# A change to a kernel

A Trainium2 kernel in raw Bass. Each change is traced through the code before it is run; then its result is given, and at the end why.

## The kernel

This version passes the check below. Parts that the changes do not touch are left out, as marked.

~~~python
from contextlib import ExitStack
import concourse.bass as bass
from concourse import mybir
F32 = mybir.dt.float32
BF16 = mybir.dt.bfloat16
I32 = mybir.dt.int32
U8 = mybir.dt.uint8
ALU = mybir.AluOpType
ACT = mybir.ActivationFunctionType
AX = mybir.AxisListType
P = 128
def bass_xattn_moe_twice(nc, x, ctx_in, bias, attn_mask, mask, pad_mask,
                         w0, b0, w_router, wi, wo, w1, b1, gate_w, gate_b, expert_w, expert_b, out):
    B, S, D = x.shape
    H, J = bias.shape[1], bias.shape[3]
    DK = D // H
    NE, _, F = wi.shape
    NG = gate_w.shape[0]
    CAP = 64
    NT = S // P
    FC = F // P
    HJ = H * J
    NC = -(-HJ // P)
    HJP = NC * P
# ... lines 25 to 35 left out
    MASKED = -1e30
    LAYERS = 2
    ROUTE0, ROUTE1 = 18, 24
    ctx = ExitStack()
    with ctx:
        def sb(name, shape, dt=F32):
            return ctx.enter_context(nc.sbuf_tensor(name, shape, dt))
# ... lines 43 to 46 left out
        X = sb("X", [P, B, NT, D])
        ident = sb("ident", [P, P])
# ... lines 49 to 57 left out
        W = sb("W", [P, 8, D])
        WT = sb("WT", [P, 8, D])
# ... lines 60 to 63 left out
        ctxR = sb("ctxR", [P, HJP])
# ... lines 65 to 73 left out
        BI = [sb(f"BI{g}", [P, H, 2, J]) for g in range(2)]
        MI = [sb(f"MI{g}", [P, 2, J], I32) for g in range(2)]
        MN = [sb(f"MN{g}", [P, 2, J], BF16) for g in range(2)]
# ... lines 77 to 84 left out
        a_st = sb("a_st", [P, NT, 6])
        a_mv = sb("a_mv", [P, NT, 2])
        a_ve = sb("a_ve", [P, NT])
        a_rs = sb("a_rs", [P, NT])
        a_xn = sb("a_xn", [P, NT, D])
        a_xT = sb("a_xT", [P, S])
        qT = sb("qT", [P, S])
        xr = sb("xr", [P, NT, D])
# ... lines 93 to 100 stand in the diff
        f_rs = sb("f_rs", [P, NT])
        f_xn = sb("f_xn", [P, NT, D])
        f_xT = sb("f_xT", [P, S])
        xh = sb("xh", [P, NT, D], BF16)
        xm = sb("xm", [P, NT, D], BF16)
        xl = sb("xl", [P, NT, D], BF16)
        r_m = sb("r_m", [P, NT])
# ... lines 108 to 117 left out
        r_c = sb("r_c", [P, NT, 2, NE])
        prio = sb("prio", [P, NT, NE])
        Dm = sb("Dm", [P, NT, NE, CAP], BF16)
# ... lines 121 to 127 stand in the diff
        acc = sb("acc", [P, NT, D])
        xres = acc
        bvb = a_xn[:, 0:LAYERS, :]
        SP3 = bank("SP3", [P, 3, 512])
        TB = [bank(f"TB{n}", [P, 512]) for n in range(2)]
        MB = bank("MB", [P, 512])
        HBK = bank("HBK", [P, 512])
        EBK = bank("EBK", [P, 512])
# ... lines 136 to 144 left out
        def static_first(run):
            return isinstance(run, int) and run == 0
        def wait_alone(eng, *waits):
            held = [(q, v if isinstance(v, int) else eng.to_reg(v)) for q, v in waits]
            eng.wait_ge(s["c_idn"], 1)
            for q, v in held:
                eng.wait_ge(q, v)
        def sl(t, run):
            return t[:, bass.ds(run, 1)]
# ... lines 154 to 196 left out
        def _(pool):
# ... lines 198 to 243 left out
            def rstd(aggr, mv, ve, rs, okv, okr, run):
                wait_alone(pool, (s[aggr], NT * (run + 1)))
                g.tensor_scalar(ve[:], mv[:, :, 1], EPS, None, ALU.add).then_inc(s[okv], 1)
                pool.wait_ge(s[okv], run + 1)
                g.tensor_tensor(rs[:], ve[:], half[:], ALU.pow).then_inc(s[okr], 1)
            def a_rstd(a):
                rstd("a_aggr", a_mv, a_ve, a_rs, "a_veps", "a_rstd", a)
            def f_rstd(f):
                rstd("f_aggr", f_mv, f_ve, f_rs, "f_veps", "f_rstd", f)
            def residual_bias(a, layer):
                if layer == 0:
                    pool.wait_ge(s["ld_x"], 16 * B)
# ... lines 256 to 273 stand in the diff
                                headmask[:].unsqueeze(2).broadcast_to([P, H, J]), ALU.mult).then_inc(s["k_kb1"], 1)
            def take_values(a):
                if static_first(a):
                    pool.wait_ge(s["k_vb"], 2 * B)
                else:
                    pool.wait_ge(s["pv"], NT * a)
                g.tensor_tensor(vals[:], sl(VB, a).rearrange("p o k (h d) -> p (o k) h d", h=HQ), rowmask[:],
                                ALU.mult).then_inc(s["a_vals"], 1)
            def shift(a, i):
                pool.wait_ge(s["rowmax"], NT * a + i + 1)
                S3 = SC[i % 2][:, 0:HJ].rearrange("p (h j) -> p h j", h=H)
                g.tensor_tensor(S3, S3, mx[i % 2][:].unsqueeze(2).broadcast_to([P, H, J]), ALU.subtract)\
                    .then_inc(s["shifted"], 1)
            def mask_attn(a):
                b = a - B
                if not static_first(b):
                    pool.wait_ge(s["added"], 2 * NT * a)
                g.tensor_tensor(amp[:], am[:], sl(padn, b).broadcast_to([P, NT, J]), ALU.add)\
                    .then_inc(s["ampok"], 1)
            def split_x(f):
                wait_alone(pool, (s["f_xnok"], NT * (f + 1)), *([] if static_first(f) else [(s["m_disp"], 2 * f)]))
                base = 4 * f
                g.tensor_copy(xh[:], f_xn[:]).then_inc(s["m_split"], 1)
                pool.wait_ge(s["m_split"], base + 1)
                g.tensor_tensor(xres[:], f_xn[:], xh[:], ALU.subtract).then_inc(s["m_split"], 1)
                wait_alone(pool, (s["m_split"], base + 2))
                g.tensor_copy(xm[:], xres[:]).then_inc(s["m_split"], 1)
                pool.wait_ge(s["m_split"], base + 3)
                g.tensor_tensor(xl[:], xres[:], xm[:], ALU.subtract).then_inc(s["m_split"], 1)
            def combine_weights(f, i):
                if static_first(f) and i == 0:
                    pool.wait_ge(s["k_v"], B)
                pool.wait_ge(s["m_D"], 2 * f + i // 2 + 1)
                if i >= 2 or not static_first(f):
                    pool.wait_ge(s["m_CT"], NT * f + i - 1)
# ... lines 309 to 353 stand in the diff
            act.wait_ge(s["k_ctxT"], 1)
            sc.copy(ctxT[:].rearrange("p b j -> p (b j)"), MB[:, 0:B * J]).then_inc(s["k_ctxTs"], 1)
            for n in range(2):
                act.wait_ge(s["k_w"], n + 1)
                sc.copy(WT[:, 4 * n:4 * n + 4, :].rearrange("p n d -> p (n d)"), [HBK, EBK][n][:])\
# ... lines 359 to 372 left out
            def softmax_exp(a, i):
                act.wait_ge(s["shifted"], NT * a + i + 1)
                sc.activation(SC[i % 2][:, 0:HJ], SC[i % 2][:, 0:HJ], ACT.Exp).then_inc(s["probs"], 1)
            def copy_PT(a, i):
                t = NT * a + i
                for n, (c0, c1) in enumerate(((0, 4), (4, 8), (8, NC))):
                    act.wait_ge(s["trE"], 3 * t + n + 1)
                    if n == 0 and not static_first(a if i == 0 else 1):
                        act.wait_ge(s["pv"], t)
                    sc.copy(PT[:, c0:c1, :].rearrange("p c t -> p (c t)"),
                            TB[n % 2][:, 0:(c1 - c0) * P]).then_inc(s["PTs"], 1)
            def route_exp(route, per, k, ok, ne, run):
                act.wait_ge(s[route], per * run + k)
                sc.activation(r_e[:, :, 0:ne], r_l[:, :, 0:ne], ACT.Exp).then_inc(s[ok], 1)
            def copy_ein(f, g):
# ... lines 388 to 400 stand in the diff
                sc.copy(eo[:, k].rearrange("p g d -> p (g d)"), EBK[:, 0:2 * D]).then_inc(s["m_eos"], 1)
# ... lines 402 to 462 stand in the diff
            pe.wait_ge(s["c_idn"], 1)
            pe.wait_ge(s["ld_ctx"], 16)
            for b in range(B):
                last = te.transpose(MB[:, b * J:(b + 1) * J], ctxn[:, b, :], ident[0:J, 0:J])
            last.then_inc(s["k_ctxT"], 1)
            pe.wait_ge(s["ld_w"], 16 * 8)
            for n in range(8):
                last = te.transpose([HBK, EBK][n // 4][:, (n % 4) * D:(n % 4 + 1) * D], W[:, n, :], ident[:])
# ... lines 471 to 483 left out
            def values(b):
# ... lines 485 to 490 left out
                for c in range(NC):
# ... lines 492 to 494 left out
                    last = te.matmul(o, ctxR[:, c * P:(c + 1) * P],
                                     wv[:, :, 32 * q0:32 * (q0 + len(ks))].rearrange("p l (k x) -> p l k x", x=32),
                                     start=True, stop=True)
                last.then_inc(s["k_v"], 1)
            values(0)
            with pe.Fori(1, B) as b:
# ... lines 501 to 503 left out
            pe.wait_ge(s["k_idb"], 1)
            def a_xTr(a):
# ... lines 506 to 512 stand in the diff
                pe.wait_ge(s["a_xTs"], a + 1)
                te.matmul(MB[:], WT[:, 4 * layer, :], a_xT[:], start=True, stop=True).then_inc(s["a_qok"], 1)
            def attn_scores(a, i, layer):
                t = NT * a + i
                g, r = i // 2, i % 2
                if i == 0:
                    pe.wait_ge(s["a_qTs"], a + 1)
# ... lines 520 to 524 left out
                for n, (h0, h1) in enumerate(BANKS):
# ... lines 526 to 529 left out
                    if layer == 0:
                        last = te.matmul(SP3[:, n, 0:(h1 - h0) * J], identb[:],
# ... lines 532 to 535 left out
            def turn_probs(a, i, n, c0, c1):
# ... lines 537 to 539 left out
                if n == 0 and not static_first(a if i == 0 else 1):
                    pe.wait_ge(s["PTs"], 3 * t)
                if n == 2:
                    pe.wait_ge(s["PTs"], 3 * t + 1)
                for c in range(c0, c1):
# ... lines 545 to 556 stand in the diff
                            q, c = BLOCKS[k]
                            mine = [j for j in range(NB) if BLOCKS[j][0] == q]
                            w = (vals, rowmask)[m][:, k].rearrange("p h d -> p (h d)")
                            last = te.matmul(MB[32 * q:32 * (q + 1), m * P:(m + 1) * P], w, PT[:, c, :],
                                             start=(k == mine[0]), stop=(k == mine[-1]))
# ... lines 562 to 578 stand in the diff
                pe.wait_ge(s["f_xTs"], f + 1)
                if static_first(f):
                    pe.wait_ge(s["ld_moe"], 48)
                for i in range(NT):
                    last = te.matmul(MB[:, i * NE:(i + 1) * NE], f_xT[:, i * P:(i + 1) * P], wr_s[:],
                                     start=True, stop=True)
# ... lines 585 to 596 stand in the diff
                        te.matmul(o, second[:], oh[:, t1].rearrange("p k e -> p (k e)"),
                                  start=False, stop=False, skip_group_check=True)
                        te.matmul(o[:, NE:], ones[:], oh[:, t0, 0, :], start=False, stop=False,
                                  skip_group_check=True)
                        last = te.matmul(o[:, NE:], ones[:], oh[:, t1, 0, :], start=False, stop=True,
                                         skip_group_check=True)
# ... lines 603 to 610 stand in the diff
                    for part in (xh, xm, xl):
                        last = te.matmul([HBK, EBK][g][:], part[:, i, :], Dm[:, i].rearrange("p e c -> p (e c)"),
# ... lines 613 to 629 stand in the diff
                else:
                    pe.wait_ge(s["m_hs"], NE * f + e)
                for c in range(FC):
                    last = te.matmul(HBK[:, c * P:(c + 1) * P], wi_s[:, e, c * P:(c + 1) * P],
                                     ein[:, e].rearrange("p g c -> p (g c)"), start=True, stop=True)
                last.then_inc(s["m_h"], 1)
            def down(f, k):
                pe.wait_ge(s["m_hs"], NE * f + 2 * k + 2)
                if k > 0:
                    pe.wait_ge(s["m_eos"], NE // 2 * f + k)
# ... lines 640 to 646 stand in the diff
                pe.wait_ge(s["m_eos"], NE // 2 * (f + 1))
                for i in (2 * n, 2 * n + 1):
                    for k in range(NE // 2):
                        last = te.matmul(HBK[:, i * D:(i + 1) * D], CT[:, i, k, :], eo[:, k, i // 2, :],
                                         start=(k == 0), stop=(k == NE // 2 - 1))
                if n == 1:
                    last.then_inc(s["m_comb"], 1)
            def logits1(f):
# ... lines 655 to 658 left out
                for i in range(NT):
                    last = te.matmul(MB[:, i * NG:(i + 1) * NG], f_xT[:, i * P:(i + 1) * P], gwT[:],
                                     start=True, stop=True)
                last.then_inc(s["n_logits"], 1)
            def expert_bias(f):
                m = f - B
# ... lines 665 to 670 stand in the diff
                    .then_inc(s["n_cwT"], 1)
                pe.wait_ge(s["n_cwTs"], m + 1)
                te.matmul(EBK[:], cwT[:], eb_s[:].rearrange("k i d -> k (i d)"), start=True, stop=True)\
                    .then_inc(s["n_bias"], 1)
            def experts(f, i):
                m = f - B
# ... lines 677 to 780 stand in the diff
            dve.wait_ge(s["c_ok"], 14)
            def block_kv(b):
                if static_first(b):
# ... lines 784 to 786 left out
                v.tensor_copy(ctxR[:, 0:HJ].rearrange("p (h j) -> p h j", h=H),
                              sl(ctxT, b).broadcast_to([P, H, J])).then_inc(s["k_rep"], 1)
# ... lines 789 to 806 left out
            for n in range(LAYERS):
                v.tensor_tensor(bo[:, n, :], bo[:, n, :], MB[:, n * D:(n + 1) * D], ALU.add).then_inc(s["k_bos"], 1)
            block_kv(0)
            with dve.Fori(1, B) as b:
# ... lines 811 to 842 stand in the diff
                    .then_inc(s["a_qTs"], 1)
            def softmax_max(a, i, layer):
# ... lines 845 to 847 left out
                if layer == 0 and r == 0:
                    dve.wait_ge(s[f"biasok{g}"], 32 * (a + 1))
# ... lines 850 to 853 left out
                for n, (h0, h1, k) in enumerate(((0, 2 * HB, 2), (2 * HB, H, 1))):
# ... lines 855 to 858 left out
                    i0 = SP3[:, 2 * n:2 * n + k, 0:hh * J].rearrange("p k (h j) -> p k h j", h=hh)
                    if layer == 0:
                        i1 = BI[g][:, h0:h1, r, :].rearrange("p (k h) j -> p k h j", k=k)
                    else:
                        i1 = amp[:, i:i + 1, :].unsqueeze(1).broadcast_to(shape)
                    v.tensor_tensor(o, i0, i1, ALU.add).then_inc(s["added"], 1)
                dve.wait_ge(s["added"], 2 * t + 2)
                S3 = S_[:, 0:HJ].rearrange("p (h j) -> p h j", h=H)
                v.tensor_reduce(mx[i % 2][:], S3, AX.X, ALU.max).then_inc(s["rowmax"], 1)
# ... lines 868 to 882 stand in the diff
                rk = rank[:, 0:ne].unsqueeze(1).broadcast_to(nb)
                bc = lambda z: z[:].unsqueeze(2).broadcast_to(nb)
                step(v.tensor_reduce(r_m[:], lg, AX.X, ALU.max))
                step(v.tensor_tensor(l_, lg, bc(r_m), ALU.subtract))
                dve.wait_ge(s[exp_ok], run + 1)
                step(v.tensor_reduce(r_s[:], e_, AX.X, ALU.add))
                step(v.reciprocal(r_r[:], r_s[:]))
# ... lines 890 to 905 left out
            def route0(f, st):
                dve.wait_ge(s["m_logits"], f + 1)
                top2(st, NE, oh[:, :, 0, :], oh[:, :, 1, :], 0,
# ... lines 909 to 915 stand in the diff
                    shape = [P, 2 * NE, CAP]
                    v.tensor_tensor(Dm[:, 2 * g:2 * g + 2].rearrange("p i e c -> p (i e) c"),
                                    iota1[:].unsqueeze(1).broadcast_to(shape),
                                    prio[:, 2 * g:2 * g + 2, :].rearrange("p i e -> p (i e)").unsqueeze(2)
                                    .broadcast_to(shape), ALU.is_equal).then_inc(s["m_D"], 1)
            def add_mixture(f):
                dve.wait_ge(s["m_comb"], f + 1)
                xo = sl(X, f).rearrange("p o i d -> p (o i d)")
                v.tensor_tensor(xo, xo, HBK[:], ALU.add).then_inc(s["m_out"], 1)
            def route1(f):
                m = f - B
                st = Steps("n_route", ROUTE1 * m)
# ... lines 928 to 948 left out
            def weigh_experts(f, i):
                m = f - B
                for e in range(NE):
                    n = e // 4
                    if e % 4 == 0:
                        dve.wait_ge(s["n_eo"], 2 * NT * m + 2 * i + n + 1)
                    ins = v.scalar_tensor_tensor(acc[:, i, :], [HBK, EBK][n][:, (e % 4) * D:(e % 4 + 1) * D],
                                                 cw[:, i, e:e + 1], acc[:, i, :], ALU.mult, ALU.add)
                    if e % 4 == 3:
                        ins.then_inc(s["n_used"], 1)
                        dve.wait_ge(s["n_used"], 2 * NT * m + 2 * i + n + 1)
# ... lines 960 to 1022 stand in the diff
        'L1_xattn_Wq', 'L1_xattn_bq', 'L1_xattn_Wk', 'L1_xattn_bk', 'L1_xattn_Wv', 'L1_xattn_bv',
# ... lines 1024 to 1046 left out
~~~

## The check

Each version is built for the chip and then run in the instruction-level simulator with its race detector on. The run must end, and the outputs must be finite and agree with the reference within bounds. A version can fail by a data race, a semaphore race, a deadlock, NaN or inf, wrong values, a read of memory that it has not written, or a refusal by the build. The simulator fills memory that was never written with NaN and refuses most reads of bytes that still belong to an earlier tile.

## Change 1, to the kernel above

~~~diff
--- before.py
+++ after.py
@@ -93,8 +93,7 @@
         SC = [sb(f"SC{n}", [P, HJP]) for n in range(2)]
         mx = [sb(f"mx{n}", [P, H]) for n in range(2)]
         PT = sb("PT", [P, NC, P])
-        rc = sb("rc", [P, P])
-        oT = sb("oT", [P, P])
+        rc, oT = (ctxR[:, HJP - 2 * P:HJP - P], ctxR[:, HJP - P:HJP])
         f_st = sb("f_st", [P, NT, 6])
         f_mv = sb("f_mv", [P, NT, 2])
         f_ve = sb("f_ve", [P, NT])
@@ -121,7 +120,7 @@
         Cm = ctxR[:, 0:2 * NE * CAP].rearrange("p (n e c) -> p n e c", n=2, e=NE)
         CT = sb("CT", [P, NT, NE // 2, P])
         ein = sb("ein", [P, NE, 2, CAP])
-        hT = [sb(f"hT{n}", [P, FC, 2, CAP]) for n in range(2)]
+        hT = [sb(f"hT{n}", [P, FC, 2, CAP]) for n in range(4)]
         eo = W[:].rearrange("p (k g) d -> p k g d", g=2)
         cw = sb("cw", [P, NT, NE])
         cwT = sb("cwT", [NT * NE, P])
@@ -256,18 +255,17 @@
                     if static_first(a):
                         pool.wait_ge(s["k_bos"], LAYERS)
                 else:
-                    pool.wait_ge(s["m_out"], a - B + 1)
+                    pool.wait_ge(s["m_out"], a - B + 2)
                 if not static_first(a):
                     pool.wait_ge(s["resid"], NT * a)
                 xin = sl(X, a - B * layer).rearrange("p o i d -> p (o i) d")
                 g.tensor_tensor(xr[:], xin, bo[:, layer:layer + 1, :].broadcast_to([P, NT, D]),
                                 ALU.add).then_inc(s["a_xrok"], 1)
-            def mask_out(a):
-                for gi in range(2):
-                    wait_alone(pool, (s[f"biasok{gi}"], 32 * (a + 1)),
-                               *([] if static_first(a) else [(s["scores"], 2 * NT * a)]))
-                    g.tensor_scalar(MN[gi][:], MI[gi][:], 0, MASKED, ALU.is_equal, ALU.mult)\
-                        .then_inc(s["maskn"], 1)
+            def mask_out(a, gi):
+                wait_alone(pool, (s[f"biasok{gi}"], 32 * (a + 1)),
+                           *([] if static_first(a) else [(s["scores"], 2 * NT * a)]))
+                g.tensor_scalar(MN[gi][:], MI[gi][:], 0, MASKED, ALU.is_equal, ALU.mult)\
+                    .then_inc(s["maskn"], 1)
             def block_keys(a):
                 g.tensor_tensor(sl(KB, a + B).rearrange("p o (h j) -> p (o h) j", h=H),
                                 kT[:, 1, bass.ds(a, 1), :].broadcast_to([P, H, J]),
@@ -309,45 +307,53 @@
                 g.tensor_tensor(Cm[:, i % 2], Dm[:, i],
                                 r_p[:, i, 0:NE].unsqueeze(2).broadcast_to([P, NE, CAP]),
                                 ALU.mult).then_inc(s["m_C"], 1)
-            def step(a, la, f, lf):
-                if a is not None:
+            def stretch(a, la, f, lf, m, lm):
+                A, F_ = la is not None, lf is not None
+                if A:
                     a_rstd(a)
-                if f is not None:
+                if F_:
+                    shift(f, 3)
+                if lm == 0:
+                    combine_weights(m, 2)
+                if la == 0:
+                    mask_out(a, 0)
+                if la == 1:
+                    mask_attn(a)
+                if lm == 0:
+                    combine_weights(m, 3)
+                if A:
+                    shift(a, 0)
+                if F_ and lf == 0:
+                    block_keys(f)
+                if A:
+                    take_values(a)
+                if F_:
                     f_rstd(f)
-                if a is not None:
+                if A:
                     residual_bias(a, la)
-                    if la == 0:
-                        mask_out(a)
-                    else:
-                        mask_attn(a)
-                    take_values(a)
-                    shift(a, 0)
                     shift(a, 1)
-                if f is not None and lf == 0:
+                if la == 0:
+                    mask_out(a, 1)
+                if lf == 0:
                     split_x(f)
+                if A:
+                    shift(a, 2)
+                if lf == 0:
                     combine_weights(f, 0)
                     combine_weights(f, 1)
-                if a is not None:
-                    shift(a, 2)
-                if f is not None and lf == 0:
-                    combine_weights(f, 2)
-                    combine_weights(f, 3)
-                if a is not None:
-                    shift(a, 3)
-                    if la == 0:
-                        block_keys(a)
-            step(0, 0, None, 0)
-            step(1, 0, 0, 0)
-            with pool.Fori(2, B) as a:
-                step(a, 0, a - 1, 0)
             pool.wait_ge(s["ld_am"], 32)
             g.tensor_scalar(padn[:], padb, -3e38, 2.0, ALU.mult, ALU.mult).then_inc(s["k_pad"], 1)
             pool.wait_ge(s["k_pad"], 1)
-            step(B, 1, B - 1, 0)
-            step(B + 1, 1, B, 1)
-            with pool.Fori(2, B) as n:
-                step(n + B, 1, n + B - 1, 1)
-            step(None, 1, 2 * B - 1, 1)
+            stretch(0, 0, None, None, None, None)
+            stretch(1, 0, 0, 0, None, None)
+            with pool.Fori(2, B) as a:
+                stretch(a, 0, a - 1, 0, a - 2, 0)
+            stretch(B, 1, B - 1, 0, B - 2, 0)
+            stretch(B + 1, 1, B, 1, B - 1, 0)
+            with pool.Fori(B + 2, 2 * B) as a:
+                stretch(a, 1, a - 1, 1, a - 2, 1)
+            stretch(None, None, 2 * B - 1, 1, 2 * B - 2, 1)
+            stretch(None, None, None, None, 2 * B - 1, 1)
         @block.scalar
         def _(act):
             sc = nc.scalar
@@ -388,13 +394,12 @@
                 act.wait_ge(s["m_disp"], 2 * f + g + 1)
                 sc.copy(ein[:, :, g, :], [HBK, EBK][g][:].rearrange("p (e c) -> p e c", e=NE))\
                     .then_inc(s["m_eins"], 1)
-            def copy_CT(f):
-                for i in range(NT):
-                    act.wait_ge(s["m_CT"], NT * f + i + 1)
-                    sc.copy(CT[:, i].rearrange("p k t -> p (k t)"), [HBK, EBK][i % 2][:]).then_inc(s["m_CTs"], 1)
+            def copy_CT(f, i):
+                act.wait_ge(s["m_CT"], NT * f + i + 1)
+                sc.copy(CT[:, i].rearrange("p k t -> p (k t)"), [HBK, EBK][i % 2][:]).then_inc(s["m_CTs"], 1)
             def gelu(f, e):
                 act.wait_ge(s["m_h"], NE * f + e + 1)
-                sc.activation(hT[e % 2][:].rearrange("p c g s -> p (c g s)"), HBK[:], ACT.Gelu_apprx_tanh)\
+                sc.activation(hT[e % 4][:].rearrange("p c g s -> p (c g s)"), HBK[:], ACT.Gelu_apprx_tanh)\
                     .then_inc(s["m_hs"], 1)
             def copy_eo(f, k):
                 act.wait_ge(s["m_eo"], NE // 2 * f + k + 1)
@@ -402,61 +407,68 @@
             def copy_cwT(f):
                 act.wait_ge(s["n_cwT"], f - B + 1)
                 sc.copy(cwT[:], EBK[0:NT * NE, 0:P]).then_inc(s["n_cwTs"], 1)
-            def step(a, la, f, lf, t):
-                A, M, T = a is not None, f is not None, t is not None
-                if T:
-                    gelu(t, 4)
-                    gelu(t, 5)
+            def stretch(a, la, f, lf, m, lm):
+                A, F_ = la is not None, lf is not None
                 if A:
                     a_xTcopy(a)
-                if T:
-                    gelu(t, 6)
-                    copy_eo(t, 2)
-                    gelu(t, 7)
-                    copy_eo(t, 3)
-                if M:
+                if F_:
+                    copy_PT(f, 2)
+                if lm == 0:
+                    copy_ein(m, 0)
+                    copy_ein(m, 1)
+                if F_:
+                    softmax_exp(f, 3)
+                if lm == 0:
+                    copy_CT(m, 0)
+                    copy_CT(m, 1)
+                    copy_CT(m, 2)
+                if F_:
+                    copy_PT(f, 3)
+                if lm == 0:
+                    copy_CT(m, 3)
+                    gelu(m, 0)
+                    gelu(m, 1)
+                    gelu(m, 2)
+                    copy_eo(m, 0)
+                    gelu(m, 3)
+                if A:
+                    softmax_exp(a, 0)
+                if lm == 0:
+                    copy_eo(m, 1)
+                if A:
+                    copy_PT(a, 0)
+                if F_:
                     f_xTcopy(f)
-                if A:
-                    softmax_exp(a, 0)
-                if M and lf == 0:
+                if lf == 0:
                     route_exp("m_route", ROUTE0, 2, "m_exp", NE, f)
-                if M and lf == 1:
+                if lf == 1:
                     route_exp("n_route", ROUTE1, 3, "n_exp", NG, f - B)
                 if A:
-                    copy_PT(a, 0)
                     softmax_exp(a, 1)
-                if M and lf == 1:
+                if lm == 0:
+                    gelu(m, 4)
+                    gelu(m, 5)
+                    gelu(m, 6)
+                    copy_eo(m, 2)
+                    gelu(m, 7)
+                if A:
+                    copy_PT(a, 1)
+                if lm == 0:
+                    copy_eo(m, 3)
+                if A:
+                    softmax_exp(a, 2)
+                if lf == 1:
                     copy_cwT(f)
-                if M and lf == 0:
-                    copy_ein(f, 0)
-                if A:
-                    copy_PT(a, 1)
-                if M and lf == 0:
-                    copy_ein(f, 1)
-                    copy_CT(f)
-                if A:
-                    softmax_exp(a, 2)
-                    copy_PT(a, 2)
-                    softmax_exp(a, 3)
-                if M and lf == 0:
-                    gelu(f, 0)
-                if A:
-                    copy_PT(a, 3)
-                if M and lf == 0:
-                    gelu(f, 1)
-                    gelu(f, 2)
-                    copy_eo(f, 0)
-                    gelu(f, 3)
-                    copy_eo(f, 1)
-            step(0, 0, None, 0, None)
-            step(1, 0, 0, 0, None)
+            stretch(0, 0, None, None, None, None)
+            stretch(1, 0, 0, 0, None, None)
             with act.Fori(2, B) as a:
-                step(a, 0, a - 1, 0, a - 2)
-            step(B, 1, B - 1, 0, B - 2)
-            step(B + 1, 1, B, 1, B - 1)
-            with act.Fori(2, B) as n:
-                step(n + B, 1, n + B - 1, 1, None)
-            step(None, 1, 2 * B - 1, 1, None)
+                stretch(a, 0, a - 1, 0, a - 2, 0)
+            stretch(B, 1, B - 1, 0, B - 2, 0)
+            stretch(B + 1, 1, B, 1, B - 1, 0)
+            with act.Fori(B + 2, 2 * B) as a:
+                stretch(a, 1, a - 1, 1, a - 2, 1)
+            stretch(None, None, 2 * B - 1, 1, 2 * B - 2, 1)
+            stretch(None, None, None, None, 2 * B - 1, 1)
         @block.tensor
         def _(pe):
             te = nc.tensor
@@ -506,7 +518,7 @@
                 for i in range(NT):
                     pe.wait_ge(s["a_xnok"], NT * a + i + 1)
                     if i == 0 and not static_first(a):
-                        pe.wait_ge(s["resid"], NT * a)
+                        pe.wait_ge(s["resid"], NT * a - 2)
                     last = te.transpose(MB[:, i * P:(i + 1) * P], a_xn[:, i, :], ident[:])
                 last.then_inc(s["a_xTok"], 1)
             def query(a, layer):
@@ -545,12 +557,11 @@
                     last = te.transpose(TB[n % 2][:, (c - c0) * P:(c - c0 + 1) * P],
                                         SC[i % 2][:, c * P:(c + 1) * P], ident[:])
                 last.then_inc(s["trE"], 1)
-            def weigh_values(a, i, free):
+            def weigh_values(a, i):
                 t = NT * a + i
                 if i == 0:
                     pe.wait_ge(s["a_vals"], a + 1)
                 pe.wait_ge(s["PTs"], 3 * t + 3)
-                pe.wait_ge(*free)
                 for m in range(2):
                     for n, ks in enumerate(ROUNDS):
                         for k in ks:
@@ -562,17 +573,17 @@
                 last.then_inc(s["pv"], 1)
             def project(a, i, layer):
                 pe.wait_ge(s["normed"], NT * a + i + 1)
-                te.matmul(MB[:, 0:D], oT[:], WT[:, 4 * layer + 3, :], start=True, stop=True)\
+                if i > 0:
+                    pe.wait_ge(s["resid"], NT * a + i)
+                te.matmul(MB[:, 2 * P:2 * P + D], oT, WT[:, 4 * layer + 3, :], start=True, stop=True)\
                     .then_inc(s["proj"], 1)
             def turn(a, i):
                 turn_probs(a, i, 0, 0, 4)
                 turn_probs(a, i, 1, 4, 8)
                 turn_probs(a, i, 2, 8, NC)
-            def f_xTr(f, free):
+            def f_xTr(f):
                 for i in range(NT):
                     pe.wait_ge(s["f_xnok"], NT * f + i + 1)
-                    if i == 0:
-                        pe.wait_ge(*free)
                     last = te.transpose(MB[:, i * P:(i + 1) * P], f_xn[:, i, :], ident[:])
                 last.then_inc(s["f_xTok"], 1)
             def logits0(f):
@@ -585,12 +596,10 @@
                 last.then_inc(s["m_logits"], 1)
             def positions(f):
                 pe.wait_ge(s["m_route"], ROUTE0 * f + 16)
-                if not static_first(f):
-                    pe.wait_ge(s["m_eos"], NE // 2 * f)
                 for g in range(2):
                     t0, t1 = 2 * g, 2 * g + 1
                     for i, first in ((t0, incl), (t1, incl)):
-                        o = EBK[:, i * 2 * NE:(i + 1) * 2 * NE]
+                        o = EBK[:, 2 * P + i * 2 * NE:2 * P + (i + 1) * 2 * NE]
                         second = strict if i == t0 else incl
                         te.matmul(o, first[:], oh[:, t0].rearrange("p k e -> p (k e)"),
                                   start=True, stop=False, skip_group_check=True)
@@ -603,8 +612,8 @@
                 last.then_inc(s["m_cum"], 1)
             def dispatch(f, g):
                 pe.wait_ge(s["m_split"], 4 * f + 4)
-                if g == 0 and not static_first(f):
-                    pe.wait_ge(s["m_out"], f)
+                if g == 0:
+                    pe.wait_ge(s["m_out"], f + 1)
                 pe.wait_ge(s["m_D"], 2 * f + g + 1)
                 n = 0
                 for i in (2 * g, 2 * g + 1):
@@ -613,17 +622,16 @@
                                          start=(n == 0), stop=(n == 5))
                         n += 1
                 last.then_inc(s["m_disp"], 1)
-            def turn_C(f, i0, i1):
-                for i in range(i0, i1):
-                    pe.wait_ge(s["m_C"], NT * f + i + 1)
-                    if i < 2:
-                        pe.wait_ge(s["m_eins"], 2 * f + i + 1)
-                    else:
-                        pe.wait_ge(s["m_CTs"], NT * f + i - 1)
-                    for k in range(NE // 2):
-                        last = te.transpose([HBK, EBK][i % 2][:, k * P:(k + 1) * P],
-                                            Cm[:, i % 2, 2 * k:2 * k + 2, :].rearrange("p e c -> p (e c)"), ident[:])
-                    last.then_inc(s["m_CT"], 1)
+            def turn_C(f, i):
+                pe.wait_ge(s["m_C"], NT * f + i + 1)
+                if i < 2:
+                    pe.wait_ge(s["m_eins"], 2 * f + i + 1)
+                else:
+                    pe.wait_ge(s["m_CTs"], NT * f + i - 1)
+                for k in range(NE // 2):
+                    last = te.transpose([HBK, EBK][i % 2][:, k * P:(k + 1) * P],
+                                        Cm[:, i % 2, 2 * k:2 * k + 2, :].rearrange("p e c -> p (e c)"), ident[:])
+                last.then_inc(s["m_CT"], 1)
             def up(f, e):
                 if e == 0:
                     pe.wait_ge(s["m_CTs"], NT * f + NT)
@@ -640,7 +648,7 @@
                 for g in range(2):
                     for c in range(FC):
                         for q in range(2):
-                            last = te.matmul(EBK[q * CAP:(q + 1) * CAP, g * D:(g + 1) * D], hT[q][:, c, g, :],
+                            last = te.matmul(EBK[q * CAP:(q + 1) * CAP, g * D:(g + 1) * D], hT[(2 * k + q) % 4][:, c, g, :],
                                              wo_s[:, 2 * k + q, c, :], start=(c == 0), stop=(c == FC - 1))
                 last.then_inc(s["m_eo"], 1)
             def combine(f, n):
@@ -665,6 +673,7 @@
                 pe.wait_ge(s["n_route"], ROUTE1 * (m + 1))
                 if static_first(m):
                     pe.wait_ge(s["m_eos"], NE // 2 * B)
+                    pe.wait_ge(s["m_out"], B + 1)
                 else:
                     pe.wait_ge(s["n_used"], 2 * NT * m)
                 te.transpose(EBK[0:NT * NE, 0:P], cw[:].rearrange("p i e -> p (i e)"), ident[:])\
@@ -677,104 +686,113 @@
                 for n in range(2):
                     if i == 0:
                         pe.wait_ge(s["n_acc"], m + 1)
-                        if static_first(m):
-                            pe.wait_ge(s["m_out"], B)
-                        else:
-                            pe.wait_ge(s["n_used"], 2 * NT * m)
                     else:
                         pe.wait_ge(s["n_used"], 2 * NT * m + 2 * (i - 1) + n + 1)
                     te.matmul([HBK, EBK][n][:], f_xT[:, i * P:(i + 1) * P],
                               ew_s[:, 4 * n:4 * n + 4, :].rearrange("p e d -> p (e d)"),
                               start=True, stop=True).then_inc(s["n_eo"], 1)
-            def step(a, la, f, lf, t):
-                A, M, T = a is not None, f is not None, t is not None
-                M0, M1 = M and lf == 0, M and lf == 1
-                if T:
-                    up(t, 4)
-                    up(t, 5)
-                if M:
-                    project(f, NT - 1, 0 if isinstance(f, int) and f < B or lf == 0 else 1)
+            def stretch(a, la, f, lf, m, lm):
+                A, F_ = la is not None, lf is not None
+                if F_:
+                    project(f, 1, lf)
+                    attn_scores(f, 3, lf)
                 if A:
                     a_xTr(a)
-                if T:
-                    down(t, 2)
+                if F_:
+                    turn(f, 2)
+                if lm == 0:
+                    dispatch(m, 0)
                 if A:
                     query(a, la)
-                if T:
-                    up(t, 6)
+                if lm == 0:
+                    dispatch(m, 1)
+                if lm == 1:
+                    experts(m, 0)
+                if F_:
+                    if A:
+                        pe.wait_ge(s["a_qTs"], a + 1)
+                    weigh_values(f, 2)
+                if lm == 0:
+                    turn_C(m, 0)
+                if F_:
+                    project(f, 2, lf)
                 if A:
                     attn_scores(a, 0, la)
-                if T:
-                    up(t, 7)
-                    down(t, 3)
-                if M:
-                    f_xTr(f, (s["a_qTs"], a + 1) if A else (s["resid"], NT * 2 * B))
-                if T:
-                    combine(t, 0)
-                if M0:
+                if lm == 0:
+                    turn_C(m, 1)
+                    turn_C(m, 2)
+                if lm == 1:
+                    experts(m, 1)
+                if F_:
+                    turn(f, 3)
+                if lm == 0:
+                    turn_C(m, 3)
+                    up(m, 0)
+                if lm == 1:
+                    experts(m, 2)
+                if F_:
+                    weigh_values(f, 3)
+                if lm == 0:
+                    up(m, 1)
+                    up(m, 2)
+                    down(m, 0)
+                    up(m, 3)
+                if lm == 1:
+                    experts(m, 3)
+                if F_:
+                    project(f, 3, lf)
+                if A:
+                    attn_scores(a, 1, la)
+                if lm == 0:
+                    down(m, 1)
+                if A:
+                    turn(a, 0)
+                if F_:
+                    f_xTr(f)
+                if lf == 0:
                     logits0(f)
-                if M1:
+                if lf == 1:
                     logits1(f)
-                if T:
-                    combine(t, 1)
-                if A:
-                    attn_scores(a, 1, la)
-                    turn(a, 0)
-                    weigh_values(a, 0, (s["m_route"], ROUTE0 * f + 2) if M0 else
-                                 (s["n_route"], ROUTE1 * (f - B) + 1) if M1 else (s["a_qTs"], a + 1))
-                if M0:
+                if A:
+                    if lf == 0:
+                        pe.wait_ge(s["m_route"], ROUTE0 * f + 2)
+                    if lf == 1:
+                        pe.wait_ge(s["n_route"], ROUTE1 * (f - B) + 1)
+                    weigh_values(a, 0)
+                if lm == 0:
+                    up(m, 4)
+                    up(m, 5)
+                    up(m, 6)
+                    down(m, 2)
+                if A:
+                    project(a, 0, la)
+                if lf == 0:
                     positions(f)
-                if M1:
+                if A:
+                    attn_scores(a, 2, la)
+                if lm == 0:
+                    up(m, 7)
+                if A:
+                    turn(a, 1)
+                if lm == 0:
+                    down(m, 3)
+                if A:
+                    weigh_values(a, 1)
+                if lm == 0:
+                    combine(m, 0)
+                    combine(m, 1)
+                if lf == 1:
                     expert_bias(f)
-                if A:
-                    attn_scores(a, 2, la)
-                if M0:
-                    dispatch(f, 0)
-                if M1:
-                    experts(f, 0)
-                if A:
-                    turn(a, 1)
-                    project(a, 0, la)
-                if M0:
-                    dispatch(f, 1)
-                if M1:
-                    experts(f, 1)
-                if A:
-                    weigh_values(a, 1, (s["resid"], NT * a + 1))
-                if M0:
-                    turn_C(f, 0, 4)
-                if A:
-                    attn_scores(a, 3, la)
-                    turn(a, 2)
-                    project(a, 1, la)
-                if M1:
-                    experts(f, 2)
-                if M0:
-                    up(f, 0)
-                if A:
-                    weigh_values(a, 2, (s["resid"], NT * a + 2))
-                    turn(a, 3)
-                    project(a, 2, la)
-                if M1:
-                    experts(f, 3)
-                if M0:
-                    up(f, 1)
-                    down(f, 0)
-                if A:
-                    weigh_values(a, 3, (s["resid"], NT * a + 3))
-                if M0:
-                    up(f, 2)
-                    up(f, 3)
-                    down(f, 1)
-            step(0, 0, None, 0, None)
-            step(1, 0, 0, 0, None)
+            stretch(0, 0, None, None, None, None)
+            stretch(1, 0, 0, 0, None, None)
             with pe.Fori(2, B) as a:
-                step(a, 0, a - 1, 0, a - 2)
-            step(B, 1, B - 1, 0, B - 2)
-            step(B + 1, 1, B, 1, B - 1)
-            with pe.Fori(2, B) as n:
-                step(n + B, 1, n + B - 1, 1, None)
-            step(None, 1, 2 * B - 1, 1, None)
+                stretch(a, 0, a - 1, 0, a - 2, 0)
+            stretch(B, 1, B - 1, 0, B - 2, 0)
+            stretch(B + 1, 1, B, 1, B - 1, 0)
+            with pe.Fori(B + 2, 2 * B) as a:
+                stretch(a, 1, a - 1, 1, a - 2, 1)
+            stretch(None, None, 2 * B - 1, 1, 2 * B - 2, 1)
+            stretch(None, None, None, None, 2 * B - 1, 1)
         @block.vector
         def _(dve):
             v = nc.vector
@@ -811,32 +829,41 @@
                 block_kv(b)
             dve.wait_ge(s["k_kb"], B)
             dve.wait_ge(s["k_vb"], 2 * B)
-            def layer_norm(pre, st, mv, rs, xn, run, b, freed, split=None):
-                xin = sl(X, b).rearrange("p o i d -> p (o i) d")
-                for i in range(NT):
-                    v.bn_stats(st[:, i, :], xin[:, i, :]).then_inc(s[pre + "_stats"], 1)
+            v.memset(r_m[:], 0.0).then_inc(s["m_out"], 1)
+            def x_of(run, layer):
+                return sl(X, run - B * layer).rearrange("p o i d -> p (o i) d")
+            def statistics(pre, st, mv, run, layer, i0, i1):
+                for i in range(i0, i1):
+                    v.bn_stats(st[:, i, :], x_of(run, layer)[:, i, :]).then_inc(s[pre + "_stats"], 1)
+            def aggregate(pre, st, mv, run):
                 for i in range(NT):
                     wait_alone(dve, (s[pre + "_stats"], NT * run + i + 1))
                     v.bn_aggr(mv[:, i, :], st[:, i, :]).then_inc(s[pre + "_aggr"], 1)
+            def layer_norm(pre, mv, rs, xn, run, layer):
                 if not static_first(run):
-                    dve.wait_ge(s[freed], run)
-                    if split is not None:
-                        dve.wait_ge(s["m_split"], split)
+                    dve.wait_ge(s[pre + "_xTok"], run)
+                    if pre == "f":
+                        dve.wait_ge(s["m_split"], 4 * run if layer == 0 else 4 * B)
                 dve.wait_ge(s[pre + "_rstd"], run + 1)
                 for i in range(NT):
-                    v.tensor_scalar(xn[:, i, :], xin[:, i, :], mv[:, i, 0:1], rs[:, i:i + 1],
+                    v.tensor_scalar(xn[:, i, :], x_of(run, layer)[:, i, :], mv[:, i, 0:1], rs[:, i:i + 1],
                                     ALU.subtract, ALU.mult).then_inc(s[pre + "_xnok"], 1)
+            def a_stats(a, layer):
+                if layer == 1:
+                    wait_alone(dve, (s["m_out"], a - B + 2))
+                elif static_first(a):
+                    dve.wait_ge(s["ld_x"], 16 * B)
+                statistics("a", a_st, a_mv, a, layer, 0, NT)
+                aggregate("a", a_st, a_mv, a)
             def a_norm(a, layer):
-                if layer == 0:
-                    if static_first(a):
-                        dve.wait_ge(s["ld_x"], 16 * B)
-                else:
-                    dve.wait_ge(s["m_out"], a - B + 1)
-                layer_norm("a", a_st, a_mv, a_rs, a_xn, a, a - B * layer, "a_xTok")
+                layer_norm("a", a_mv, a_rs, a_xn, a, layer)
+            def f_stats(f, layer, i0, i1):
+                wait_alone(dve, (s["resid"], NT * f + i1))
+                statistics("f", f_st, f_mv, f, layer, i0, i1)
+                if i1 == NT:
+                    aggregate("f", f_st, f_mv, f)
             def f_norm(f, layer):
-                dve.wait_ge(s["resid"], NT * (f + 1))
-                layer_norm("f", f_st, f_mv, f_rs, f_xn, f, f - B * layer, "f_xTok",
-                           4 * f if layer == 0 else 4 * B)
+                layer_norm("f", f_mv, f_rs, f_xn, f, layer)
             def scale_q(a, layer):
                 dve.wait_ge(s["a_qok"], a + 1)
                 v.tensor_scalar(qT[:], MB[:], bcol[:, 3 * layer:3 * layer + 1], SCALE, ALU.add, ALU.mult)\
@@ -868,15 +895,15 @@
             def normalise(a, i):
                 t = NT * a + i
                 dve.wait_ge(s["pv"], t + 1)
-                v.reciprocal(rc[:], MB[:, P:2 * P]).then_inc(s["recips"], 1)
+                v.reciprocal(rc, MB[:, P:2 * P]).then_inc(s["recips"], 1)
                 dve.wait_ge(s["recips"], t + 1)
-                v.tensor_tensor(oT[:], MB[:, 0:P], rc[:], ALU.mult).then_inc(s["normed"], 1)
+                v.tensor_tensor(oT, MB[:, 0:P], rc, ALU.mult).then_inc(s["normed"], 1)
             def add_residual(a, i, layer):
                 dve.wait_ge(s["proj"], NT * a + i + 1)
                 if i == 0:
                     dve.wait_ge(s["a_xrok"], a + 1)
                 xo = sl(X, a - B * layer).rearrange("p o i d -> p (o i) d")
-                v.tensor_tensor(xo[:, i, :], MB[:, 0:D], xr[:, i, :], ALU.add).then_inc(s["resid"], 1)
+                v.tensor_tensor(xo[:, i, :], MB[:, 2 * P:2 * P + D], xr[:, i, :], ALU.add).then_inc(s["resid"], 1)
             def top2(step, ne, o1, o2, k, lg, exp_ok, run):
                 nb = [P, NT, ne]
                 l_, e_, p_, p2, q_, k_ = (z[:, :, 0:ne] for z in (r_l, r_e, r_p, r_p2, r_q, r_k))
@@ -909,7 +936,7 @@
                      MB[:, 0:NT * NE].rearrange("p (i e) -> p i e", i=NT), "m_exp", f)
             def slots(f, st):
                 dve.wait_ge(s["m_cum"], f + 1)
-                st(v.tensor_tensor(r_c[:].rearrange("p i k e -> p (i k e)"), EBK[:, 0:NT * 2 * NE],
+                st(v.tensor_tensor(r_c[:].rearrange("p i k e -> p (i k e)"), EBK[:, 2 * P:2 * P + NT * 2 * NE],
                                    oh[:].rearrange("p i k e -> p (i k e)"), ALU.mult))
                 st(v.tensor_tensor(prio[:], r_c[:, :, 0, :], r_c[:, :, 1, :], ALU.add))
                 for g in range(2):
@@ -960,63 +987,69 @@
                     else:
                         ins.then_inc(s["n_sum"], 1)
                         dve.wait_ge(s["n_sum"], 6 * (NT * m + i) + 3 * n + e % 4 + 1)
-            def step(a, la, f, lf, t):
-                A, M, T = a is not None, f is not None, t is not None
-                M0, M1 = M and lf == 0, M and lf == 1
-                lp = 0 if isinstance(f, int) and f < B or lf == 0 else 1
-                if M:
-                    normalise(f, NT - 1)
+            def stretch(a, la, f, lf, m, lm):
+                A, F_ = la is not None, lf is not None
+                if A:
+                    a_stats(a, la)
+                if F_:
+                    add_residual(f, 1, lf)
+                    softmax_max(f, 3, lf)
                 if A:
                     a_norm(a, la)
-                if M:
-                    add_residual(f, NT - 1, lp)
+                if lm == 1:
+                    weigh_experts(m, 0)
+                if A:
+                    scale_q(a, la)
+                if F_:
+                    normalise(f, 2)
+                if lm == 1:
+                    weigh_experts(m, 1)
+                if F_:
+                    add_residual(f, 2, lf)
+                if A:
+                    softmax_max(a, 0, la)
+                if lm == 1:
+                    weigh_experts(m, 2)
+                if F_:
+                    normalise(f, 3)
+                if lm == 1:
+                    weigh_experts(m, 3)
+                if F_:
+                    f_stats(f, lf, 0, NT - 1)
+                    add_residual(f, 3, lf)
+                    f_stats(f, lf, NT - 1, NT)
+                if A:
+                    softmax_max(a, 1, la)
+                if F_:
                     f_norm(f, lf)
-                if A:
-                    scale_q(a, la)
-                    softmax_max(a, 0, la)
-                if M0:
+                if lf == 0:
                     st = Steps("m_route", ROUTE0 * f)
                     route0(f, st)
-                if M1:
+                if lf == 1:
                     route1(f)
-                if T:
-                    add_mixture(t)
-                if A:
-                    softmax_max(a, 1, la)
+                if A:
                     normalise(a, 0)
-                if M0:
+                    add_residual(a, 0, la)
+                    softmax_max(a, 2, la)
+                if lf == 0:
                     slots(f, st)
                     assert st.n == ROUTE0
-                if M1:
+                if A:
+                    normalise(a, 1)
+                if lm == 0:
+                    add_mixture(m)
+                if lf == 1:
                     start_acc(f)
-                if A:
-                    softmax_max(a, 2, la)
-                if M1:
-                    weigh_experts(f, 0)
-                if A:
-                    add_residual(a, 0, la)
-                    normalise(a, 1)
-                if M1:
-                    weigh_experts(f, 1)
-                if A:
-                    softmax_max(a, 3, la)
-                    add_residual(a, 1, la)
-                if M1:
-                    weigh_experts(f, 2)
-                if A:
-                    normalise(a, 2)
-                    add_residual(a, 2, la)
-                if M1:
-                    weigh_experts(f, 3)
-            step(0, 0, None, 0, None)
-            step(1, 0, 0, 0, None)
+            stretch(0, 0, None, None, None, None)
+            stretch(1, 0, 0, 0, None, None)
             with dve.Fori(2, B) as a:
-                step(a, 0, a - 1, 0, a - 2)
-            step(B, 1, B - 1, 0, B - 2)
-            step(B + 1, 1, B, 1, B - 1)
-            with dve.Fori(2, B) as n:
-                step(n + B, 1, n + B - 1, 1, None)
-            step(None, 1, 2 * B - 1, 1, None)
+                stretch(a, 0, a - 1, 0, a - 2, 0)
+            stretch(B, 1, B - 1, 0, B - 2, 0)
+            stretch(B + 1, 1, B, 1, B - 1, 0)
+            with dve.Fori(B + 2, 2 * B) as a:
+                stretch(a, 1, a - 1, 1, a - 2, 1)
+            stretch(None, None, 2 * B - 1, 1, 2 * B - 2, 1)
+            stretch(None, None, None, None, 2 * B - 1, 1)
 _INS = ['x', 'ctx_1024', 'fside_Bx16xSxS2_0', 'fside_SxS2_0', 'mask_BxSxS2_ik1', 'mask_BxS2_bf0',
         'L0_xattn_Wq', 'L0_xattn_bq', 'L0_xattn_Wk', 'L0_xattn_bk', 'L0_xattn_Wv', 'L0_xattn_bv',
         'L0_xattn_Wo', 'L0_xattn_bo', 'L0_ffn_w_router', 'L0_ffn_wi', 'L0_ffn_wo',
~~~

### Trace

1. The hunks, in order.
 - `rc`, `oT` become the last 2P columns of `ctxR`; `hT` grows from 2 to 4 buffers.
 - Pool: `residual_bias` waits `m_out` one higher; `mask_out` is split by `gi`; `step` becomes `stretch`; the `padn` computation moves to the front; `block_keys(a)` becomes `block_keys(f)`.
 - ACT: `copy_CT` per `i`, `hT[e % 4]`, new order.
 - PE: `a_xTr` waits `resid` at `NT * a - 2`; `weigh_values` and `f_xTr` lose `free`; `project` writes `MB[:, 2P:2P+D]`; `positions` writes `EBK[:, 2P...]` and loses its `m_eos` wait; `dispatch` and `expert_bias` wait on shifted `m_out`; `experts` loses two waits; new order.
 - DVE: a `memset(r_m)` increments `m_out`; the norms are split; reads of `MB` and `EBK` move to the new columns; new order.

2. Does `rc`/`oT` in `ctxR` hit `Cm`? With NE = 8 and CAP = 64, `Cm` is columns 0 to 1023. D is 128 (`HBK` holds four D). The tail starts at `HJP - 256`, so it is clear if NC >= 10. `H` and `J` are not printed, so NC is not fixed; `(8, NC)` only gives NC > 8. This stays open. Against setup: `normalise(0, 0)` waits `pv`, which follows every `values` matmul on PE, and the Trainium skill says matmuls complete in program order. Every use of `rc` and `oT` has lost its `[:]`. Growth is 4 KiB for `hT`, less 1 KiB; the total cannot be formed.

3. Do the `m_out` counts agree? The memset gives 1 and `add_mixture(f)` makes it f + 2. `residual_bias` and `a_stats` wait `a - B + 2`, which is the mixture of that sample. `dispatch(f, 0)` waits f + 1, mixtures 0..f-1. `expert_bias` waits B + 1, all of them. All increments are DVE's. Consistent. The memset of `r_m` is far ahead of `top2`, with DVE waits on its own later increments in between.

4. `hT` with four slots: `gelu(m, 4)` writes `hT[0]`, read by `down(m, 0)`; ACT's earlier `copy_eo(m, 0)` waited `m_eo`. `gelu(m, 6)` needs `down(m, 1)`, covered by `copy_eo(m, 1)`. `gelu(m+1, 0)` needs `down(m, 2)`, covered by `copy_eo(m, 2)`. Closed.

5. Deadlock, middle trip. PE reaches `scores(a, 0)` after `turn_C(m, 0)` and `project(f, 2)`. Pool's `mask_out(a, 0)` comes after `combine_weights(m, 2)`, which needs `m_CT` 4m+1 from `turn_C(m, 0)`: earlier on PE. `combine_weights(m, 3)` needs `turn_C(m, 1)`, and `turn_C(m, 3)` follows it. ACT takes `copy_PT(f, 3)` between `copy_CT(m, 2)` and `copy_CT(m, 3)`; PE has `turn(f, 3)` between the same turns. `up(m, 7)`, `turn(a, 1)`, `down(m, 3)` match ACT's `gelu 7`, `copy_PT(a, 1)`, `copy_eo 3`. No cycle there.

6. Layer 1: `weigh_experts(m, 1)` follows `normalise(f, 2)`, whose `weigh_values(f, 2)` precedes `experts(m, 1)`; `experts(m, 2)` waits for `weigh_experts(m, 1)`. `weigh_experts(m, 3)` precedes `add_residual(f, 3)`, and `experts(m, 3)` precedes `project(f, 3)`. `f_xT` is overwritten only after `f_xTr(f)`, which PE issues after `experts(m, 3)`. The dropped waits in `experts` follow from `n_acc`, since `start_acc` comes after `add_mixture` and earlier `weigh_experts` on DVE. Closed.

7. Two places rest on lines left out. `block_keys(B-1)` now follows `shift(B, 0)`; that is fine if `attn_scores` waits `k_kb1` per sample, a cycle if it waits for B at once. The `ld_am` wait is now before `stretch(0, ...)`; its DMA's place in the queue is not printed. Neither is counted as a finding.

8. `MB` bytes. `a_xTr(a)` writes the whole bank: `resid` 4a - 2 means `add_residual(f, 1)` is done. `query` waits `a_xTs`; `weigh_values(f, 2)` waits `a_qTs`. `f_xTr` waits `f_xnok`, which DVE issues after `add_residual(f, 3)`. `weigh_values(a, 0)` waits for the route steps. By bytes, no overlap.

9. `MB` by bank. The Trainium skill's PSUM page says two engines on one bank and quadrant at once raise `PSUM_COLLISION`, disjoint columns included, so ordering must be by bank. After `project(f, 2)` increments `proj`, DVE runs `v.tensor_tensor(xo[:, i, :], MB[:, 2 * P:2 * P + D], ...)`. PE goes on to `weigh_values(f, 3)`, which writes `MB[.., 0:256]`. Its old wait `(s["resid"], NT * a + 3)` is gone; what remains is `PTs` at 3t+3. Does that imply `resid` 4f+3? `copy_PT(f, 3)` needs `exp(f, 3)`, `shift(f, 3)` and `softmax_max(f, 3)`, which DVE issues before `add_residual(f, 2)`. The printed `experts(m, 2)` wait reaches only `weigh_experts(m, 1)`, also before it. `scores(a, 1)` would need `softmax_max(a, 0)`, but comes later on PE. Nothing printed orders the pair.

10. The same at the first trip: `project(0, 0)`, then `scores(0, 2)`, `turn(0, 1)`, `weigh_values(0, 1)`. `add_residual(0, 0)` waits also for `a_xrok`; the PE chain reaches back to `softmax_max(0, 1)` only, before `normalise(0, 0)` on DVE. Not ordered by bank. The next `project` does wait `resid`, but after `weigh_values`.

11. `EBK`. `down(m, 2)` fills columns 0 to 255, ACT's `copy_eo(m, 2)` reads them, and `positions(f)` now writes 256 to 319 without the `m_eos` wait. `project(a, 0)` between them waits only for DVE's `normed`. So PE may write the bank while ACT reads it. Then `slots(f)` on DVE reads 256 to 319 while `down(m, 3)` writes 0 to 255; `down` waits `m_hs` and `m_eos` only. Bytes are disjoint, the bank is the same. DVE reaches `slots` only after `softmax_max(a, 2)`, so the overlap with `down(m, 3)` is a real one in time, not only a missing edge.

12. Accumulation bits: each `start=True` clears the bank, but `project`, `down` and `positions` groups finish on PE before the next opens. No wrong sums from that.

13. Weighing. Bytes and counts are consistent on the printed lines. What stands is unordered access by two engines to one PSUM bank in `MB` (from the first stretch on) and `EBK` (from the stretch with a = 2), where the removed waits or, for `slots(f)` against `down(m, 3)`, the old order on PE used to order it. If only byte overlap were tested, the version could pass; with bank conflicts counted, the forecast is a data race, met first in `MB`. The hidden `k_kb1` wait is the lesser risk.

Verdict before the run: it fails with a data race (chance of passing: 42 in 100).

### Result

The version failed with a data race.

~~~text
PsumBankConflict: PSUM bank conflict (core 0): PE WRITE(MB) and the earlier DVE READ(MB) both use PSUM bank 5, partitions 0-31, and nothing orders them: the earlier instruction is DVE instruction #51 and engine PE is only synchronized with DVE instructions through #50.
Prior Instruction I-3592 : DVE TensorTensor wait:S[a_xrok]>=1 out=[dt.float32@X_set:[[2048, 128], [1, 128]]] in=[dt.float32@MB_set+256:[[512, 128], [1, 128]], dt.float32@xr_set:[[512, 128], [1, 128]]] op=AluOpType.add  update:S[resid]++1
Current Instruction I-1265 :  PE Matmult wait:S[PTs]>=6 out=[dt.float32@MB_set:[[512, 32], [1, 128]]] in=[dt.float32@PT_set:[[1280, 128], [1, 128]], dt.float32@vals_set:[[416, 128], [1, 32]]] start_tensor_calc=True stop_tensor_calc=False tile_size=(128, 32) tile_position=(0, 0) 
Prior Instruction Traceback:
  File
~~~

## Trying a fix

Step 10 found it. `PTs`>=6 is `weigh_values(0, 1)` on PE; `a_xrok`>=1, reading `MB`+256, is DVE #51, `add_residual(0, 0)`; PE knows DVE only through #50. Step 9 names the later instance, step 11 both `EBK` pairs, mended too. The message's traceback is cut.

~~~diff
--- before.py
+++ after.py
@@ -563,4 +563,6 @@
                     pe.wait_ge(s["a_vals"], a + 1)
                 pe.wait_ge(s["PTs"], 3 * t + 3)
+                if i > 0:
+                    pe.wait_ge(s["resid"], NT * a + i)
                 for m in range(2):
                     for n, ks in enumerate(ROUNDS):
@@ -574,6 +576,4 @@
             def project(a, i, layer):
                 pe.wait_ge(s["normed"], NT * a + i + 1)
-                if i > 0:
-                    pe.wait_ge(s["resid"], NT * a + i)
                 te.matmul(MB[:, 2 * P:2 * P + D], oT, WT[:, 4 * layer + 3, :], start=True, stop=True)\
                     .then_inc(s["proj"], 1)
@@ -597,4 +597,6 @@
             def positions(f):
                 pe.wait_ge(s["m_route"], ROUTE0 * f + 16)
+                if not static_first(f):
+                    pe.wait_ge(s["m_eos"], NE // 2 * f - 1)
                 for g in range(2):
                     t0, t1 = 2 * g, 2 * g + 1
@@ -776,4 +778,6 @@
                     turn(a, 1)
                 if lm == 0:
+                    if lf == 0:
+                        pe.wait_ge(s["m_route"], ROUTE0 * f + 17)
                     down(m, 3)
                 if A:
~~~

`resid` now gates each later `weigh_values`. `positions` waits for `copy_eo(m, 2)`, count 4f - 1; `down(m, 3)` waits for the first step of `slots(f)`, 18f + 17. Each awaited event needs only PE work already issued, so no printed cycle appears. The last stretch with `lm == 0` has `lf == 1` and skips the route wait. A late `block_keys` against an unprinted `k_kb1` wait, or another race behind the first, could still fail it. Chance of passing: 77 in 100.

The patched version passed the check.

The pass confirms that the three waits together close the printed races without a deadlock in the simulator; the patched version was not run on a chip. It is a cure. No run tested the two `EBK` waits alone. PE gives up overlapping `weigh_values` with the add before it, `positions(f)` with `copy_eo(m, 2)`, and `down(m, 3)` with the first step of `slots(f)`. The forecast's "needs only PE work already issued" is false as worded: each awaited event also needs other engines, as `add_residual(0, 0)` needs Pool's `a_xrok`. What holds on the printed lines is that the PE work behind each event comes earlier in PE's own order.

## Why change 1 failed

The deciding rule is in the message and the Trainium skill's PSUM page: two engines must be kept apart by bank and quadrant, not by column. That page gives `PSUM_COLLISION` and wrong data for disjoint columns too, so a chip is harmed whenever the two overlap in time; whether they would here is not run.

Before the change, `pe.wait_ge(*free)` in `weigh_values`, for `i` from 1 to 3, held PE until the preceding residual add had read the bank.

The trace in hindsight. The forecast was right, and step 10 named the exact pair.

Step 10 is false in "the PE chain reaches back to `softmax_max(0, 1)` only": `project(0, 0)` waits `normed` 1, so PE is tied through `normalise(0, 0)`, likely one DVE instruction short of the add.

Step 12 is false in "groups finish on PE before the next opens": in `down` the q = 0 and q = 1 groups interleave over c; they are safe because they use partitions 0-63 and 64-127.

The PT row of 1280 gives NC = 10, closing step 2's question about `Cm`. Step 7 rested on left-out lines; the patched version keeps both orders, so its pass answers them for the simulator.

Step 11's `EBK` fault was not reached by the failing run. Step 11 goes too far in "a real one in time": the order of the printed lines shows a missing edge, not when the two accesses run.

To carry over. When a change moves a PSUM result to other columns of the same bank and drops or delays a wait, check that any two accesses by different engines to the same bank and 32-partition quadrant are still ordered, one way or the other, even where the bytes are disjoint.
